# A change to a kernel

A Trainium2 kernel in Tile. Each change is traced through the code before it is run; then its result is given, and at the end why.

## The inputs

The reference program's inputs, by name, type and shape:

~~~text
x: float32 [3125, 256]
src: int32 [50000]
dst: int32 [50000]
edge_attr_64: float32 [50000, 64]
edge_type_16: int32 [50000]
edge_weight: float32 [50000]
edge_weight1: float32 [50000, 1]
node_type_100: int32 [3125]
node_vec1: float32 [3125, 1]
L0_gnn_weight: float32 [16, 256, 256]
L0_ffn_router_w: float32 [8, 256]
L0_ffn_w1: float32 [8, 256, 256]
L0_ffn_b1: float32 [8, 256]
L0_ffn_w2: float32 [8, 256, 256]
L0_ffn_b2: float32 [8, 256]
L1_gnn_embed_table: float32 [100, 256]
L1_gnn_W_dist: float32 [64, 256]
L1_gnn_b_dist: float32 [256]
L1_gnn_W_comb: float32 [512, 256]
L1_gnn_b_comb: float32 [256]
L1_ffn_attention_mask: float32 [8, 1, 1, 128]
L1_ffn_wr: float32 [256, 1]
L1_ffn_br: float32 [1]
L1_ffn_w1: float32 [256, 1024]
L1_ffn_b1: float32 [1024]
L1_ffn_w2: float32 [1024, 256]
L1_ffn_b2: float32 [256]
L2_gnn_W_self: float32 [256, 256]
L2_gnn_W_func: float32 [256, 256]
L2_gnn_W_att: float32 [1, 576]
L2_ffn_gate_w: float32 [256, 16]
L2_ffn_gate_b: float32 [16]
L2_ffn_w1: float32 [16, 256, 512]
L2_ffn_b1: float32 [16, 512]
L2_ffn_w2: float32 [16, 512, 256]
L2_ffn_b2: float32 [16, 256]
L2_ffn_gamma: float32 [256]
L2_ffn_beta: float32 [256]
L3_gnn_W_proj: float32 [256, 256]
L3_gnn_b_proj: float32 [256]
L3_gnn_W_l: float32 [256, 256]
L3_gnn_b_l: float32 [256]
L3_gnn_W_r: float32 [256, 256]
L3_gnn_gamma: float32 [256]
L3_gnn_beta: float32 [256]
L3_ffn_gamma: float32 [256]
L3_ffn_beta: float32 [256]
L3_ffn_Wr: float32 [256, 8]
L3_ffn_br: float32 [8]
L3_ffn_W1: float32 [8, 256, 512]
L3_ffn_b1: float32 [8, 512]
L3_ffn_W2: float32 [8, 512, 256]
L3_ffn_b2: float32 [8, 256]
~~~

## The kernel

This version passes the check below. Parts that the changes do not touch are left out, as marked.

~~~python
import math
from contextlib import ExitStack, contextmanager
import concourse.bass as bass
import concourse.tile as tile
from concourse import mybir
from concourse._compat import with_exitstack
from concourse.masks import make_identity
F32 = mybir.dt.float32
BF16 = mybir.dt.bfloat16
I32 = mybir.dt.int32
AF = mybir.ActivationFunctionType
OP = mybir.AluOpType
# ... lines 13 to 16 left out
P = 128
N = 3125
NT = 25
NP = NT * P
NV = N - (NT - 1) * P
D = 256
E = 50000
EP = 125
ET = 400
# ... lines 26 to 34 left out
GT = 5
# ... lines 36 to 38 left out
TN = 126
TV = N - (NT - 1) * TN
NX = NT * TN
GN = 6
GC = TN // GN
# ... lines 44 to 46 left out
EPAD = E + NPAD * P
F_SRC, F_CODE, F_NORM, F_DST, F_CUT, F_W0, F_W1, F_EID = range(8)
# ... lines 49 to 69 left out
def tile_gnn_ffn(ctx: ExitStack, tc: tile.TileContext, a: dict, out: bass.AP):
    nc = tc.nc
    per = ctx.enter_context(tc.tile_pool(name="per", bufs=1))
    small = ctx.enter_context(tc.tile_pool(name="small", bufs=2))
    dram = ctx.enter_context(tc.tile_pool(name="dram", bufs=1, space=DRAM))
# ... lines 75 to 77 left out
    def psums(**bufs):
        with tc.tile_pool(name="psum", bufs=1, space=PSUM) as p:
# ... lines 80 to 83 left out
    def ps(tag, shape):
        return banks["pool"].tile(shape, F32, name=tag, tag=tag, bufs=banks["bufs"][tag])
    flip = [0]
    def evac(dst, src):
        flip[0] ^= 1
        if flip[0]:
            nc.scalar.copy(dst, src)
        else:
            nc.vector.tensor_copy(dst, src)
# ... lines 93 to 98 left out
    def gather(dst, table, idx):
        return nc.gpsimd.indirect_dma_start(
            out=dst, out_offset=None, in_=table, in_offset=bass.IndirectOffsetOnAxis(ap=idx, axis=0))
# ... lines 102 to 104 left out
    def scatter(table, idx, src, group):
        st = put(table, idx, src)
        tc.declare_no_dep(st.ins, group=group, reason="each row has one place")
        tc.add_to_no_dep_group(group, st.ins)
    ident = per.tile([P, P], F32, name="ident")
    ones = per.tile([P, P], F32, name="ones")
    upper = per.tile([P, P], F32, name="upper")
    iota_f = per.tile([P, P], F32, name="iota_f")
    iota_p = per.tile([P, 1], F32, name="iota_p")
# ... lines 114 to 120 left out
    has = per.tile([P, NT], F32, name="has")
# ... lines 122 to 130 left out
    def flat(v):
        return v.rearrange("(p t) -> p t", p=EP)
    nc.gpsimd.memset(ones, 1.0)
    make_identity(nc, ident)
    nc.gpsimd.iota(iota_f, pattern=[[1, P]], base=0, channel_multiplier=0,
                   allow_small_or_imprecise_dtypes=True)
    nc.gpsimd.iota(iota_p, pattern=[[0, 1]], base=0, channel_multiplier=1,
                   allow_small_or_imprecise_dtypes=True)
    nc.gpsimd.affine_select(out=upper, in_=ones, compare_op=OP.is_gt, fill=0.0, base=0,
# ... lines 140 to 144 left out
    nc.vector.tensor_single_scalar(valid, iota_p, float(NV), op=OP.is_lt)
    def rsq_steps(s, key, v, n, pool, pre="rs_", bufs=2):
        m = v.shape[0]
        ve = pool.tile([P, n], F32, name=f"{pre}v{n}", bufs=bufs)[:m]
        r = pool.tile([P, n], F32, name=f"{pre}r{n}", bufs=bufs)[:m]
        q = pool.tile([P, n], F32, name=f"{pre}q{n}", bufs=bufs)[:m]
        s[key] = r
        nc.vector.tensor_scalar_add(ve, v, LN_EPS)
        yield
        nc.vector.tensor_scalar(q.bitcast(I32), ve.bitcast(I32), 1, None, op0=OP.arith_shift_right)
        yield
        nc.vector.tensor_scalar(r.bitcast(I32), q.bitcast(I32), -1.0, float(0x5F3759DF), op0=OP.mult, op1=OP.add)
        yield
        for _ in range(3):
            nc.vector.scalar_tensor_tensor(q, r, -0.5, r, op0=OP.mult, op1=OP.mult)
            yield
            nc.vector.tensor_tensor(q, q, ve, op=OP.mult)
            yield
            nc.vector.scalar_tensor_tensor(r, q, 1.5, r, op0=OP.add, op1=OP.mult)
            yield
    def rsqrt(v, n, pool=small, bufs=2):
        s = {}
        for _ in rsq_steps(s, "r", v, n, pool, bufs=bufs):
            pass
        return s["r"]
    def ln(dst, src, n, gamma=None, beta=None):
        m = src.shape[0]
        st = small.tile([P, n, 6], F32, name=f"ln_st{n}")[:m]
        mv = small.tile([P, n, 2], F32, name=f"ln_mv{n}")[:m]
        for t in range(n):
            nc.vector.bn_stats(st[:, t, :], src[:, t, :])
            nc.vector.bn_aggr(mv[:, t, :], st[:, t, :])
        r = rsqrt(mv[:, :, 1], n)
        for t in range(n):
            nc.vector.tensor_scalar(dst[:, t, :], src[:, t, :], mv[:, t, 0:1], r[:, t : t + 1],
# ... lines 180 to 185 left out
    def transpose(dst, src, n, copy=evac):
        for k in range(2):
            pt = ps("tp", [P, n, P])
            for i in range(n):
                nc.tensor.transpose(pt[:, i, :], src[:, i, k * P : (k + 1) * P], ident)
            copy(dst[:, k, :].rearrange("p (i j) -> p i j", j=P), pt)
# ... lines 192 to 196 left out
    def top2_steps(lg, nt, n, pool, comb, res, pre=""):
        h = lg.shape[0]
        io = iota_f[:h, :n].unsqueeze(1).to_broadcast([h, nt, n])
        m = [pool.tile([P, nt], F32, name=f"{pre}t2_m{i}_{nt}")[:h] for i in range(2)]
        oh = [pool.tile([P, nt, n], F32, name=f"{pre}t2_o{i}_{nt}")[:h] for i in range(2)]
        w = pool.tile([P, nt, n], F32, name=f"{pre}t2_w_{nt}")[:h]
        ix = pool.tile([P, nt], F32, name=f"{pre}t2_ix_{nt}")[:h]
        def full(x):
            return x.unsqueeze(2).to_broadcast([h, nt, n])
        for i in range(2):
# ... lines 207 to 214 left out
            nc.vector.tensor_tensor(oh[i], io, full(ix), op=OP.is_equal)
# ... lines 216 to 223 left out
        nc.scalar.activation(d, d, AF.Tanh, scale=0.5)
# ... lines 225 to 236 left out
    def top2(lg, nt, n, pool, comb):
        res = {}
        for _ in top2_steps(lg, nt, n, pool, comb, res):
            pass
        return res["oh"], res["w"]
    rec2 = dram.tile([E + P, 2], F32, name="rec2")
    dsr = dram.tile([EP + 1, ET], F32, name="dsr")
    md = dram.tile([5, EPAD], F32, name="md")
    md2 = dram.tile([3, EPAD], F32, name="md2")
    tab = dram.tile([NX, 2 * D], F32, name="tab")
    ex = dram.tile([NX, 2 * D], F32, name="ex")
    tabr = dram.tile([NX, VW], F32, name="tabr")
    tab2 = dram.tile([NP, ZW], F32, name="tab2")
    xg2, yg2, xg3, yg3 = ([dram.tile([places(n, c) + (k[0] == "x") * 2 * P * (c[1] - c[0]), D], F32, name=f"{k}_{i}") for i, c in enumerate(ch)]
                          for k, n, ch in (("xg2", 16, CH2), ("yg2", 16, CH2), ("xg3", 8, CH3), ("yg3", 8, CH3)))
    def split(pool, dsti, pre):
# ... lines 253 to 256 left out
        nc.vector.tensor_scalar(hii, dsti, 7, None, op0=OP.arith_shift_right)
        nc.vector.tensor_copy(hif, hii)
        nc.vector.tensor_copy(dstf, dsti)
        nc.vector.scalar_tensor_tensor(lof, hif, -128.0, dstf, op0=OP.mult, op1=OP.add)
        return hif, lof, dstf
    def onehots(eb, hif, lof, b):
# ... lines 263 to 265 left out
        nc.vector.tensor_tensor(oh, iota_f[:EP, :32].unsqueeze(1).to_broadcast([EP, BT, 32]),
                                hif[:, s].unsqueeze(2).to_broadcast([EP, BT, 32]), op=OP.is_equal)
        nc.vector.tensor_tensor(ol, iota_f[:EP, :].unsqueeze(1).to_broadcast([EP, BT, P]),
                                lof[:, s].unsqueeze(2).to_broadcast([EP, BT, P]), op=OP.is_equal)
        return oh, ol
    def before_nodes(pool, eb, hif, lof, pre):
# ... lines 272 to 283 left out
        pt = ps("tp", [P, 32])
        nc.tensor.transpose(pt, degr, ident[:32, :32])
        nc.vector.tensor_copy(deg, pt)
        pb = ps("tp", [P, 2, 32])
        nc.tensor.matmul(pb[:, 0, :], upper, deg, start=True, stop=True)
        nc.tensor.matmul(pb[:, 1, :], ones, deg, start=True, stop=True)
        nc.vector.tensor_copy(tot, pb[:, 1, :])
        nc.vector.tensor_tensor_scan(run, ones[:, :32], tot, 0.0, op0=OP.mult, op1=OP.add)
        nc.vector.tensor_sub(run, run, tot)
        nc.vector.tensor_tensor(beg, run, pb[:, 0, :], op=OP.add)
        return beg
    w1st = ctx.enter_context(ExitStack())
    wb = w1st.enter_context(tc.tile_pool(name="wb", bufs=1))
    wrel = wb.tile([P, 2, 16, D], F32, name="w_rel")
    wd = wb.tile([65, D], F32, name="w_d")
    mixI = wb.tile([P, NT], I32, name="mixI")
    startF = wb.tile([P, NT], F32, name="startF")
    unsorted = wb.tile([P, 1], F32, name="unsorted")
    prest = w1st.enter_context(ExitStack())
    pp = prest.enter_context(tc.tile_pool(name="pre", bufs=1))
    pb = prest.enter_context(tc.tile_pool(name="pre2", bufs=2))
    prest.enter_context(psums(tp=2, mm=2))
    dsti = pp.tile([EP, ET], I32, name="dsti")
    nc.sync.dma_start(dsti, flat(a["dst"]))
    d1 = pp.tile([EP, ET], I32, name="fl_d1")
    dn = a["dst"]
# ... lines 310 to 319 stand in the diff
        t = pp.tile([EP, ET], dt, name="e_" + name)
        nc.scalar.dma_start(t, flat(a[name]))
        return t
    srci = edge_in("src", I32)
    typi = edge_in("edge_type_16", I32)
    xs0 = []
    for i in range(5):
        xg = pp.tile([P, 5, D], F32, name=f"n_x{i}")
        t = 5 * i
        m = 5 if i < 4 else 4
        if i == 4:
            nc.gpsimd.memset(xg[:, 4, :], 0.0)
            nc.sync.dma_start(xg[:TV, 4, :], a["x"][(NT - 1) * TN :, :])
        nc.sync.dma_start(xg[:TN, :m], a["x"][t * TN : (t + m) * TN, :].rearrange("(t p) d -> p t d", p=TN))
        xs0.append(xg)
        if i == 0:
            wgt = edge_in("edge_weight", F32)
            norm = edge_in("edge_weight1", F32)
    nc.scalar.dma_start(wd[0:1, :], a["L1_gnn_b_dist"])
    nc.scalar.dma_start(wd[1:65, :], a["L1_gnn_W_dist"])
    eid = pp.tile([EP, ET], F32, name="e_eid")
    nc.gpsimd.iota(eid, pattern=[[1, ET]], base=0, channel_multiplier=ET, allow_small_or_imprecise_dtypes=True)
    none = pp.tile([1, ET], F32, name="e_none")
    nc.gpsimd.memset(none, -1.0)
# ... lines 344 to 367 stand in the diff
    col = pp.tile([P, 4], F32, name="q_col")
    stt = nc.vector.scalar_tensor_tensor
    nc.vector.tensor_scalar(col, iota_f[:, 1:5], float(GC), None, op0=OP.mult)
    nc.vector.tensor_scalar(col, col, iota_p, None, op0=OP.is_le, op1=OP.add, accum_out=fld)
    stt(grp, fld, -float(GC), iota_p, op0=OP.mult, op1=OP.add)
    nc.vector.tensor_scalar(off, fld, float(EPAD), None, op0=OP.mult)
    pf = ps("tp", [P, P])
    nc.tensor.transpose(pf, grp.to_broadcast([P, P]), ident)
    sel = wb.tile([P, R1], F32, name="q_sel")
    nc.vector.tensor_scalar(sel, pf[:, :R1], iota_p, None, op0=OP.is_equal)
    node = wb.tile([P, NT], F32, name="q_node")
# ... lines 379 to 384 stand in the diff
        with tc.tile_pool(name="srt", bufs=1) as ep, tc.tile_pool(name="srt2", bufs=2) as eb, \
                psums(acc=1, mm=2, tp=1):
            room = wrel.rearrange("p k r d -> p (k r d)")[:EP]
            cols = room[:, : 8 * ET].rearrange("p (t q) -> p t q", q=8)
            lower = ep.tile([P, P], F32, name="lower")
            nc.gpsimd.affine_select(out=lower, in_=ones, compare_op=OP.is_gt, fill=0.0, base=0,
                                    pattern=[[-1, P]], channel_multiplier=1)
            for v, q in ((srci, Q_SRC), (typi, Q_TYP), (wgt, Q_W), (norm, Q_W1), (dsti, Q_DST)):
                nc.vector.tensor_copy(cols[:, :, q], v)
            for q in (Q_EW, RW - 1):
                nc.vector.memset(cols[:, :, q], 0.0)
            nc.vector.tensor_copy(cols[:, :, Q_EID], eid)
            a3 = bcast(a["L2_gnn_W_att"][:, 2 * D :], 64, ep, "s_a3")
            hif, lof, dstf = split(ep, dsti, "s_")
            beg = before_nodes(ep, eb, hif, lof, "s_")
            pt = ps("tp", [32, P])
            nc.tensor.transpose(pt, beg, ident)
# ... lines 402 to 404 left out
            cnt = eb.tile([32, P], F32, name="s_cnt")
            nc.tensor.matmul(pc, ident[:32, :32], begr, start=True, stop=False, skip_group_check=True)
            nc.scalar.copy(cnt, pc)
            dstt = a["dst_t"]
            attr = a["edge_attr_64"].rearrange("(p t) d -> p t d", p=EP)
            for b in range(ET // BT):
                s = slice(b * BT, (b + 1) * BT)
                n = BT * EP
                row = eb.tile([P, n], I32, name="s_row")
                nc.sync.dma_start(row, bass.AP(tensor=dstt.tensor, offset=dstt.offset + b * n, ap=[[0, P], [1, n]]))
                rhi = eb.tile([32, n], I32, name="s_rhi", bufs=1)
                nc.vector.tensor_scalar(rhi, row[:32], 7, None, op0=OP.arith_shift_right)
                oht = eb.tile([32, n], F32, name="s_oht", bufs=1)
                nc.vector.tensor_scalar(oht, rhi, iota_p[:32], None, op0=OP.is_equal)
                oh, ol = onehots(eb, hif, lof, b)
                before = eb.tile([EP, 2, BT], F32, name="s_before")
                junk = eb.tile([EP, P], F32, name="s_junk")
                for i in range(BT):
                    j = b * BT + i
                    e = slice(i * EP, (i + 1) * EP)
                    pg = ps("mm", [EP, P])
                    nc.tensor.matmul(pg, oht[:, e], cnt, start=True, stop=True)
                    nc.vector.scalar_tensor_tensor(junk, iota_f[:EP, :], lof[:, j : j + 1], pg, op0=OP.is_equal,
                                                   op1=OP.mult, accum_out=before[:, 0, i : i + 1])
                    nc.vector.scalar_tensor_tensor(junk[:, :EP], row[:EP, e], dstf[:, j : j + 1], lower[:EP, :EP],
                                                   op0=OP.is_equal, op1=OP.mult, accum_out=before[:, 1, i : i + 1])
                    if j < ET - 1:
                        nc.tensor.matmul(pc, oh[:, i, :], ol[:, i, :], start=False, stop=False,
                                         skip_group_check=True)
                        cnt = eb.tile([32, P], F32, name="s_cnt")
                        nc.scalar.copy(cnt, pc)
# ... lines 436 to 441 left out
                nc.vector.tensor_tensor(prod, at, a3[:EP].unsqueeze(1).to_broadcast([EP, BT, 64]), op=OP.mult)
# ... lines 443 to 453 left out
            for v, q in ((srci, Q_SRC), (typi, Q_TYP), (wgt, Q_W), (norm, Q_W1), (dsti, Q_DST), (ews, Q_EW),
                         (eid, Q_EID)):
# ... lines 456 to 458 left out
    dstf = pp.tile([EP, ET], F32, name="e_dstf")
    nc.vector.tensor_copy(dstf, dsti)
    nc.sync.dma_start(dsr[1:, :], dstf)
    nc.sync.dma_start(dsr[:1, :], none)
    nc.sync.dma_start(flat(md[F_DST, :E]), dstf)
    pf = ps("tp", [P, EP])
    nc.tensor.transpose(pf, dstf[:, 0:1].to_broadcast([EP, P]), ident[:EP, :EP])
    first = wb.tile([P, EP], F32, name="first")
    nc.vector.tensor_copy(first, pf)
    class Search:
        def __init__(self, pool, bufs, m, node, begin, pre):
            self.pool, self.bufs, self.m, self.node, self.begin, self.pre = pool, bufs, m, node, begin, pre
            self.row = pool.tile([P, NT], F32, name=pre + "row")
            self.rowi = pool.tile([P, NT], I32, name=pre + "rowi")
            self.rows = {}
        def heads(self, t):
            junk = self.bufs.tile([P, EP], F32, name="q_heads")
            nc.vector.tensor_scalar(junk, first, self.node[:, t : t + 1], None, op0=OP.is_lt, op1=OP.add,
                                    accum_out=self.row[:, t : t + 1])
        def places(self, s):
            row = self.row[:, s]
            nc.vector.tensor_scalar(row, row, 1.0, None, op0=OP.max)
            nc.vector.tensor_copy(self.rowi[:, s], row)
            nc.vector.tensor_scalar(row, row, float(ET), -float(ET), op0=OP.mult, op1=OP.add)
        def fetch(self, t):
            self.rows[t] = self.bufs.tile([P, ET], F32, name="q_rows", bufs=2)
            gather(self.rows[t][: self.m], dsr, self.rowi[: self.m, t : t + 1])
        def count(self, t):
            r = self.rows.pop(t)
            m = self.m
            nc.vector.tensor_scalar(r[:m], r[:m], self.node[:m, t : t + 1], None, op0=OP.is_lt, op1=OP.add,
                                    accum_out=self.begin[:m, t : t + 1])
            nc.vector.tensor_add(self.begin[:m, t : t + 1], self.begin[:m, t : t + 1], self.row[:m, t : t + 1])
    find = Search(wb, wb, GC, node, startF, "q_")
# ... lines 493 to 498 stand in the diff
    code = pp.tile([EP, ET], F32, name="e_code")
    stt(code, dstf, 16.0, typi, op0=OP.mult, op1=OP.add)
# ... lines 501 to 506 stand in the diff
    nc.vector.tensor_single_scalar(lt, wgt, CUTOFF, op=OP.is_lt)
    nc.vector.tensor_scalar(ci, wgt, 1.0 / (2 * CUTOFF), None, op0=OP.mult)
# ... lines 509 to 537 stand in the diff
            for g in list(gens):
                try:
                    next(g)
                except StopIteration:
                    gens.remove(g)
    def starts(t, n, pf):
        nc.tensor.matmul(pf[:R1, :n], sel[:GC, :], startF[:GC, t : t + n], start=True, stop=True)
        nc.vector.tensor_scalar(mixI[:R1, t : t + n], pf[:R1, :n], off[:R1], None, op0=OP.add)
    def meta_load(t, pool):
        m = pool.tile([R1, P], F32, name="m_m", bufs=2)
        gather(m, words(md), mixI[:R1, t : t + 1])
# ... lines 549 to 577 stand in the diff
            w[name] = dst
            nc.scalar.dma_start(dst, src)
        def rows(m, name):
            k, n = m.shape
# ... lines 582 to 587 stand in the diff
        yield
        w["01"] = pool.tile([P, 8, 2, 256], F32, name="w_01")
        w["02"] = pool.tile([P, 8, 2, 256], F32, name="w_02")
        for e in range(8):
            nc.scalar.dma_start(w["01"][:, e], a["L0_ffn_w1"][e].rearrange("(k p) f -> p k f", p=P))
            yield
            nc.scalar.dma_start(w["02"][:, e], a["L0_ffn_w2"][e].rearrange("(f p) d -> p f d", p=P))
            yield
        loads("c", *rows(a["L1_gnn_W_comb"], "c"))
        yield
        nc.scalar.dma_start(wfa[:, :, :D], a["L2_gnn_W_func"].rearrange("(k p) n -> p k n", p=P))
        loads("bc", pool.tile([P, D], F32, name="w_bc"), same(a["L1_gnn_b_comb"], D))
        loads("wr", pool.tile([P, D], F32, name="w_wr"), same(a["L1_ffn_wr"], D))
        yield
    def first_zeros():
        exv = ex.rearrange("(p r) d -> p (r d)", p=TN)
        for c in range(0, NT * 2 * D, ET):
            nc.sync.dma_start(exv[:, c : c + ET], zero[:TN])
            yield
        nc.sync.dma_start(tab2[NX:, :], zero[: NP - NX, :ZW])
        nc.sync.dma_start(rec2[E:, :], zero[:, :2])
        for f in range(3):
            nc.sync.dma_start(md2[f, E:].rearrange("(p c) -> p c", c=P), zero[:NPAD, :P])
# ... lines 611 to 618 left out
    def beyond(eb, pt):
        with tc.If(nc.values_load(ovf_i[:1, :1], min_val=0, max_val=1) > 0):
            of = eb.tile([8, 1], F32, name="o_of", bufs=1)
            oi = eb.tile([8, 1], I32, name="o_oi", bufs=1)
            nc.vector.tensor_scalar(of, iota_p[:8], float(EPAD), None, op0=OP.mult)
            with tc.For_i(0, -(-E // P), 1):
# ... lines 625 to 634 left out
                gather(m[:5], words(md), oi[:5])
                gather(m2[:3], words(md2), oi[:3])
                nc.tensor.transpose(pt[:, 0, :5], m[:5], ident[:5, :5])
                nc.tensor.transpose(pt[:, 0, 5:8], m2[:3], ident[:3, :3])
                nc.vector.tensor_copy(mt, pt[:, 0, :8])
                nc.vector.tensor_scalar(dst, mt[:, F_DST : F_DST + 1], float(NX - 1), None, op0=OP.min)
                stt(typ, mt[:, F_DST : F_DST + 1], -16.0, mt[:, F_CODE : F_CODE + 1], op0=OP.mult, op1=OP.add)
                nc.vector.tensor_copy(ix[:, 0:1], mt[:, F_SRC : F_SRC + 1])
                nc.vector.tensor_copy(ix[:, 1:2], mt[:, F_EID : F_EID + 1])
                nc.vector.tensor_copy(ix[:, 2:3], dst)
                nc.vector.memset(at1, 1.0)
                gather(xe, tab, ix[:, 0:1])
                gather(at1[:, 1:], a["edge_attr_64"], ix[:, 1:2])
                for k in range(2):
                    nc.tensor.transpose(pt[:, 0, :P], xe[:, k * P : (k + 1) * P], ident)
                    nc.vector.tensor_copy(xt[:, k, :], pt[:, 0, :P])
                nc.vector.memset(msg, 0.0)
                for r in range(16):
                    for k in range(2):
                        nc.tensor.matmul(pt[:, 1, :], xt[:, k, :], wrel[:, k, r, :], start=(k == 0), stop=(k == 1))
                    nc.vector.tensor_scalar(cf, typ, float(r), mt[:, F_W0 : F_W0 + 1], op0=OP.is_equal, op1=OP.mult)
                    stt(msg[:, :D], pt[:, 1, :], cf, msg[:, :D], op0=OP.mult, op1=OP.add)
                f, same = xt[:65, 1, :], xt[:, 0, :]
                nc.tensor.transpose(pt[:65, 0, :P], at1, ident)
                nc.vector.tensor_copy(f, pt[:65, 0, :P])
                nc.tensor.matmul(pt[:, 1, :], f, wd, start=True, stop=True)
                stt(msg[:, D:], pt[:, 1, :], mt[:, F_W1 : F_W1 + 1], xe[:, D:], op0=OP.mult, op1=OP.mult)
                nc.tensor.transpose(pt[:, 0, :P], dst.to_broadcast([P, P]), ident)
                nc.vector.tensor_scalar(same, pt[:, 0, :P], dst, None, op0=OP.is_equal)
                nc.tensor.matmul(pt.rearrange("p i d -> p (i d)"), same, msg, start=True, stop=True)
                gather(xe, ex, ix[:, 2:3])
                nc.vector.tensor_add(xe, xe, pt.rearrange("p i d -> p (i d)"))
                put(ex, ix[:, 2:3], xe)
    def stage_one(late, cp, eb):
# ... lines 669 to 671 left out
        mts, sis, raw = {}, {}, {0: first_meta}
# ... lines 673 to 677 left out
        def meta(t):
            pt = bank()[:, 0, :R1]
            nc.tensor.transpose(pt, raw.pop(t), ident[:R1, :R1])
# ... lines 681 to 685 left out
            c, d, u = mt[:, F_CODE], mt[:, F_DST], mt[:, F_CUT]
            nc.vector.tensor_scalar_add(d, d, -float(TN * t))
            stt(c, c, -16.0 * TN * t, j96, op0=OP.add, op1=OP.subtract)
# ... lines 689 to 704 left out
        nxt = {"g": 0, "f": 0, "s": 0}
        def fetch_rows():
            k = nxt["g"]
            if k < len(wins):
                nxt["g"] += 1
                t, j = wins[k]
                rows[k] = eb.tile([P, 2 * D], F32, name="g", bufs=G_BUFS)
                gather(rows[k], tab, sis[t][:, j : j + 1])
        def fetch_feats():
            k = nxt["f"]
            if k < len(wins):
                nxt["f"] += 1
                t, j = wins[k]
                feats[k] = eb.tile([65, P], F32, name="f", bufs=F_BUFS)
                v = nc.values_load(mixI[j : j + 1, t : t + 1], engines={EN.SP}, min_val=0, max_val=E)
                nc.sync.dma_start(feats[k], a["attr_t"][:, bass.ds(v, P)])
        def build():
            k = nxt["s"]
            if k < len(wins):
                nxt["s"] += 1
# ... lines 725 to 730 left out
                nc.vector.tensor_scalar(s0, iota_f[:, :GW], m[:, F_CODE, j : j + 1], m[:, F_NORM, j : j + 1],
                                        op0=OP.is_equal, op1=OP.mult)
                nc.vector.tensor_scalar(s1, iota_f[:, a : a + m1], m[:, F_DST, j : j + 1], m[:, F_CUT, j : j + 1],
                                        op0=OP.is_equal, op1=OP.mult)
                sums[k] = s0, s1
        cur = {}
        def window(k):
            t, j = wins[k]
            if not second[k]:
                cur["c"] = ps("c0", [P, 2, D])
            pc, g = cur["c"], rows[k]
# ... lines 742 to 756 left out
        def add_up(t, b):
            if b == 0:
                cur["agg"] = ps("agg", [P, D])
            agg, begun = cur["agg"], b > 0
# ... lines 761 to 773 left out
        def weigh(t, i):
            if i == 0:
                cur["f"] = ps("f0", [P, D])
            for r in (2 * i, 2 * i + 1):
                for h in range(2):
                    nc.tensor.matmul(cur["f"][:TN], aT[:, h, r, :], wrel[:, h, r, :], start=(r == 0 and h == 0),
                                     stop=(r == 15 and h == 1))
            if i == 7:
                x = x_of[t // 2][:TN, t % 2, :]
                nc.vector.tensor_add(x, x, cur["f"][:TN])
# ... lines 784 to 794 left out
        def load_e(q, i):
            n = size(q)
            e = e_of[q, i] = eb.tile([P, 2, D], F32, name=f"e{i}", bufs=1)
            nc.sync.dma_start(e[:TN, :n], rows126(ex, 2 * q, n)[:, :, i * D : (i + 1) * D])
        def flip_rows(n, src, dst, k):
            pt = bank().rearrange("p i d -> p (i d)")[:, : n * TN]
            for i in range(n):
                nc.tensor.transpose(pt[:, i * TN : (i + 1) * TN], src[:TN, i, k * P : (k + 1) * P], ident[:TN, :TN])
            nc.scalar.copy(dst[:, k, : n * TN], pt)
        def norm_steps(n, src, pre, put_):
            s = {}
            st = eb.tile([P, 2, 6], F32, name=pre + "st", bufs=1)[:TN]
            mv = eb.tile([P, 2, 2], F32, name=pre + "mv", bufs=1)[:TN]
            for i in range(n):
                nc.vector.bn_stats(st[:, i, :], src[:, i, :])
            for i in range(n):
                nc.vector.bn_aggr(mv[:, i, :], st[:, i, :])
            yield
            for k, _ in enumerate(rsq_steps(s, "r", mv[:, :n, 1], n, eb, pre, 1)):
                if k % 3 == 2:
                    yield
            nm = eb.tile([P, 2], F32, name=pre + "nm", bufs=1)[:TN, :n]
            stt(nm, mv[:, :n, 0], -1.0, s["r"], op0=OP.mult, op1=OP.mult)
            yield
            for i in range(n):
                put_(i, s["r"][:, i : i + 1], nm[:, i : i + 1])
            yield
        xt_of, comb_of = {}, {}
        def route(q):
# ... lines 824 to 828 left out
            yield from norm_steps(n, x, "a_", lambda i, r, b: nc.scalar.activation(
                xn[:, i, :], x[:, i, :], AF.Identity, bias=b, scale=r))
# ... lines 831 to 845 left out
            for k, _ in enumerate(top2_steps(lg[:TN, :n], n, 8, cp, comb[:TN, :n], {})):
# ... lines 847 to 850 left out
            for i in range(n):
                nc.tensor.transpose(pt[:8, i, :], comb[:TN, i, :], ident[:TN, :TN])
# ... lines 853 to 861 left out
        def experts(q):
# ... lines 863 to 865 left out
            for e in range(9):
# ... lines 867 to 869 left out
                if e < 8:
                    h = eb.tile([P, 2, 2 * TN], F32, name="b_h0", bufs=2)
                    for i in range(2):
# ... lines 873 to 876 left out
                        nc.scalar.activation(h[:, i, : n * TN], ph, AF.Gelu,
                                             bias=w["b01"][:, 2 * e + i : 2 * e + i + 1])
                        yield
                if last is not None:
                    for i in range(n):
# ... lines 882 to 885 left out
                        stt(x[:TN, i, :], py, comb_of[q][:TN, i, e - 1 : e], x[:TN, i, :], op0=OP.mult, op1=OP.add)
                        yield
                last = h
        def combine(q):
# ... lines 890 to 895 left out
            steps = norm_steps(n, x, "c_", lambda i, r, b: nc.scalar.activation(
                xn[:, i, :], x[:, i, :], AF.Identity, bias=b, scale=r))
# ... lines 898 to 916 left out
            nc.vector.tensor_tensor(x, x, w["bc"][:TN].unsqueeze(1).to_broadcast([TN, n, D]), op=OP.add)
            yield
            v = eb.tile([P, 2 * VW], F32, name="v", bufs=1)[:TN].rearrange("p (i d) -> p i d", i=2)
            yield from norm_steps(n, x, "c_", lambda i, r, b: nc.scalar.activation(
                v[:, i, V_M:], x[:, i, :], AF.Identity, bias=b, scale=r))
# ... lines 922 to 924 left out
            steps = norm_steps(n, y, "c_", lambda i, r, b: nc.scalar.activation(
                v[:, i, V_N : V_N + D], v[:, i, V_X : V_X + D], AF.Identity, bias=b, scale=r))
            for i in range(n):
                junk = eb.tile([P, D], F32, name="junk", bufs=1)
                t = 2 * q + i
                m = TV if t == NT - 1 else TN
                stt(junk[:m], v[:m, i, V_M:], 1.0, w["wr"][:m], op0=OP.mult, op1=OP.mult,
                    accum_out=wt[:m, t : t + 1])
# ... lines 933 to 948 left out
            nc.sync.dma_start(rows126(tab2, 2 * q, n), z[:TN, :n])
            nc.sync.dma_start(rows126(tabr, 2 * q, n), v[:, :n])
            yield
        class Flow:
            PARTS = ((route, 22, 25), (experts, 32, 56), (combine, 34, 52))
            def __init__(self, q):
                self.q, self.part, self.gen = q, 0, None
# ... lines 956 to 988 left out
        for _ in range(2):
            build()
        for _ in range(F_BUFS):
            fetch_feats()
        for _ in range(G_BUFS):
# ... lines 994 to 1027 left out
        for _ in bg:
            pass
    def background(eb, bank):
        def flatb():
            return bank().rearrange("p i d -> p (i d)")
        def tp(width):
# ... lines 1034 to 1085 left out
        for i in range(2):
# ... lines 1087 to 1091 left out
            for k in range(2):
                junk = eb.tile([P, D], F32, name="w_junk", bufs=1)
# ... lines 1094 to 1157 left out
        nc.tensor.matmul(pk, ones, cum, start=True, stop=True)
# ... lines 1159 to 1161 left out
        nc.vector.tensor_tensor_scan(base, ones, tot, 0.0, op0=OP.mult, op1=OP.add)
# ... lines 1163 to 1166 left out
        nxt = chosen(0)
        for t in range(NT):
            sel, nxt = nxt, (chosen(t + 1) if t + 1 < NT else None)
# ... lines 1170 to 1198 left out
        nxt = both(0)
        yield
        for t0 in range(0, NT, 5):
# ... lines 1202 to 1210 left out
        nc.vector.tensor_single_scalar(has, degR, 0.0, op=OP.is_gt)
# ... lines 1212 to 1247 left out
    with tc.tile_pool(name="late", bufs=1) as late, tc.tile_pool(name="cp", bufs=1) as cp, \
            tc.tile_pool(name="eb", bufs=2) as eb, psums(c0=2, pw=2, agg=1, f0=1, w=2):
# ... lines 1250 to 1271 left out
    with tc.tile_pool(name="f1", bufs=1) as fp, tc.tile_pool(name="f1b", bufs=2) as fb, psums(mm=3, y=3, tp=2):
# ... lines 1273 to 1281 left out
            pt = ps("tp", [P, n])
# ... lines 1283 to 1285 left out
        junk = fp.tile([P, NT], F32, name="f_junk")
# ... lines 1287 to 1290 left out
        nc.vector.tensor_scalar(junk, wtb, 0.0, None, op0=OP.is_ge, op1=OP.add, accum_out=c1)
# ... lines 1292 to 1298 left out
        for sh in range(28, -1, -4):
# ... lines 1300 to 1305 left out
            cnt = fp.tile([P, 16], F32, name="f_cnt")
# ... lines 1307 to 1310 left out
            nc.vector.tensor_scalar(pick16[:, :n], total(cnt[:, :n], n, "f_t"), kk, None, op0=OP.is_ge, op1=OP.add,
                                    accum_out=c1)
# ... lines 1313 to 1327 left out
        with tc.If(tie > 0):
            with tc.tile_pool(name="f1t", bufs=1) as tp_:
                row = tp_.tile([P, NX], F32, name="f_row")
# ... lines 1331 to 1338 left out
                    pt = ps("tp", [P, P])
                    nc.tensor.transpose(pt, wtb[:, t : t + 1].to_broadcast([P, P]), ident)
                    nc.vector.tensor_copy(row[:, t * TN : (t + 1) * TN], pt[:, :TN])
                for t in range(NT):
                    w_ = wtb[:, t : t + 1]
                    nc.vector.tensor_scalar(less, row[:, :N], w_, None, op0=OP.is_gt, op1=OP.add,
                                            accum_out=cn[:, t, 0:1])
# ... lines 1346 to 1352 left out
        pm = ps("tp", [P, 2, NT])
# ... lines 1354 to 1375 left out
        nc.vector.tensor_tensor(oh, oh, pick.unsqueeze(2).to_broadcast([P, NT, KB]), op=OP.mult)
# ... lines 1377 to 1394 left out
                ph = ps("mm", [P, n * P])
# ... lines 1396 to 1428 left out
        for j in range(len(jobs) + 2):
            nxt = blocks_of(*jobs[j]) if j < len(jobs) else None
# ... lines 1431 to 1440 left out
    def turned(dst, src, scale=None, bias=None):
        m = src.shape[0]
        pt = ps("tp", [P, 512])[:, : 2 * P].rearrange("p (k c) -> p k c", k=2)
# ... lines 1444 to 1447 left out
        else:
            for k in range(2):
                nc.scalar.activation(dst[:, k, :], pt[:, k, :m], AF.Identity, bias=bias[:, k : k + 1],
                                     scale=scale[:, k : k + 1])
# ... lines 1452 to 1472 left out
    class Plan:
# ... lines 1474 to 1490 left out
        def run(self, until=None, rings=()):
            while self.chains:
# ... lines 1493 to 1507 left out
                start, _, engine, c = min((b for b in best if b[0] <= first + 0.05), key=lambda b: (b[3][0], b[3][1], b[0], b[1]))
# ... lines 1509 to 1526 left out
    def turned_steps(TP, dst, src, f, us, scale=None, bias=None, which=("ACT",)):
# ... lines 1528 to 1530 left out
        pt = ps("tp", [P, 512])[:, : 2 * P].rearrange("p (k c) -> p k c", k=2)
# ... lines 1532 to 1534 left out
        for k in range(1 if scale is None else 2):
# ... lines 1536 to 1538 left out
            elif plan[0].on == "ACT":
                nc.scalar.activation(dst[:, k, :], pt[:, k, :m], AF.Identity, bias=bias[:, k : k + 1],
                                     scale=scale[:, k : k + 1])
# ... lines 1542 to 1547 left out
    def norm_steps(dst, src, n, pool, pre, ready, twice=False, which=("ACT",)):
        st = pool.tile([P, GT, 6], F32, name=pre + "st", bufs=1)
        mv = pool.tile([P, GT, 2], F32, name=pre + "mv", bufs=1)
        nm = pool.tile([P, GT], F32, name=pre + "nm", bufs=1)
# ... lines 1552 to 1582 left out
                xf = yield from turned_steps(R["tp"], xt, src[:, i, :], ready[i], us, *args, **kw)
# ... lines 1584 to 1597 left out
    class Experts:
        def __init__(self, key, n, act, chunks, pool, xg, yg, scale=None, bias=None):
# ... lines 1600 to 1631 left out
        def route(self, c, t0, g, lg, f, residual, R, pre="ro_"):
# ... lines 1633 to 1666 left out
            mx, q, pf = small_("mx", [1]), small_("q", [2, GT])[:, :, :g], small_("pf", [2, GT])[:, :, :g]
# ... lines 1668 to 1709 left out
                pt = ps("tp", [P, 512])[:n, :P]
# ... lines 1711 to 1758 left out
        def run(self, c, R):
            pool, (_, _, m, k) = self.pool, self.chunks[c]
            cols = m * k
            def turn(e):
# ... lines 1763 to 1767 left out
                for q in range(2):
                    f = yield "PE", 0.13 * k, (xl, R["tp"])
                    free = R["tp"].take()
                    pt = ps("tp", [P, 512])
# ... lines 1772 to 1776 left out
                    if self.scale is not None:
                        nc.scalar.activation(xt[:, q, :], pt[:, :cols], AF.Identity, bias=self.bias[:, q : q + 1],
                                             scale=self.scale[:, q : q + 1])
# ... lines 1780 to 1793 left out
                    ph = ps("mm", [P, 512])[:, :cols]
# ... lines 1795 to 1820 left out
        def rest(self, tiles):
            n, pool = self.n, self.pool
            pt = ps("tp", [P, 512])
# ... lines 1824 to 1829 left out
            with tc.If(nc.values_load(ovi[:1, :1], min_val=0, max_val=1) > 0):
                ec = pool.tile([P, 1], F32, name="ro_ec")
                nc.vector.memset(ec, 0.0)
                with tc.For_i(0, n, 1):
                    row = pool.tile([P, 1], I32, name="ro_row")
# ... lines 1835 to 1848 left out
                            ph = ps("mm", [P, 512])[:, :P]
# ... lines 1850 to 1876 left out
    with tc.tile_pool(name="g2", bufs=2) as gp, \
            tc.tile_pool(name="w2", bufs=1) as wp, psums(tp=2, mm=2, y=1, u=2, pu=1):
# ... lines 1879 to 1950 left out
        def attend():
            for t in order2:
# ... lines 1953 to 1955 left out
                f = yield from turned_steps(R["tp"], xt, xn, xin[t], 0.36)
# ... lines 1957 to 1965 left out
                nm = gp.tile([P, 1], F32, name="g_nm")
# ... lines 1967 to 2011 left out
        def table3(tiles, pre, before, after):
            yield None, 0.0, (before,)
            t0, g = tiles[0], len(tiles)
# ... lines 2015 to 2028 left out
                f = yield from turned_steps(R["tp"], xt, XN[:, t, :], ready[i], 0.36, which=("ACT", "DVE"))
# ... lines 2030 to 2064 left out
    with tc.tile_pool(name="w3", bufs=1) as wp:
# ... lines 2066 to 2072 left out
        with tc.tile_pool(name="g3", bufs=2) as gp, psums(tp=3, mm=4):
# ... lines 2074 to 2088 left out
            def stats(t):
                h = NV if t == NT - 1 else P
                for i in range(2):
                    nc.vector.bn_stats(bs[:, i, t, :], Y[:, i, t * P : t * P + h])
# ... lines 2093 to 2108 left out
                        py = ps("mm", [P, P])
# ... lines 2110 to 2116 left out
        mv = wp.tile([P, 2, 2], F32, name="c_mv")
# ... lines 2118 to 2121 left out
        nm = wp.tile([P, 2], F32, name="c_nm")
        stt(nm, mv[:, :, 0], -1.0, ga, op0=OP.mult, op1=OP.mult)
        nc.vector.tensor_add(be, be, nm)
        with tc.tile_pool(name="f3", bufs=1) as fp, psums(tp=2, mm=2, y=2, u=2):
# ... lines 2126 to 2133 left out
            def route3(c, t0, g, pre, before, after):
# ... lines 2135 to 2137 left out
                for t in range(t0, t0 + g):
                    yn = fp.tile([P, 2, P], F32, name=pre + "yn", bufs=2)
                    f = yield "ACT", 0.85, ()
                    for k in range(2):
                        nc.scalar.activation(yn[:, k, :], Y[:, k, t * P : (t + 1) * P], AF.Identity,
                                             bias=be[:, k : k + 1], scale=ga[:, k : k + 1])
# ... lines 2144 to 2230 left out
~~~

## The check

Each version is built for the chip and then run in the instruction-level simulator with its race detector on. The run must end, and the outputs must be finite and agree with the reference within bounds. A version can fail by a data race, a semaphore race, a deadlock, NaN or inf, wrong values, a read of memory that it has not written, or a refusal by the build. The simulator fills memory that was never written with NaN and refuses most reads of bytes that still belong to an earlier tile. Tile gives a tile its slot at its first write; tiles of one tag take their slots in the order in which the code first writes them, while other ready work may be reordered; a deadlock over slots is found when the kernel is built. The race detector takes semaphore waits and drains, with what follows from them, as order. Queue order serves between TensorE's matmuls and transposes, except in the row-tile case below; on another engine it does not order a compute instruction's write after an earlier compute instruction's read, whatever the distance. It also counts as data races, when nothing orders them, two engines on one PSUM bank and 32-partition quadrant, reads included; two matmuls from different row tiles of one tiling mode into one bank and quadrant; and two Pool instructions in which different Q7 cores both read or both write the same 16 partitions, the cores being counted from each operand's start partition. A wait on an engine's compute instruction covers its earlier compute instructions. Most reads of SBUF or PSUM bytes last written under another tensor's name are refused, padding included.

## Change 1, to the kernel above

~~~diff
--- before.py
+++ after.py
@@ -310,10 +310,16 @@
     nc.vector.memset(d1, N)
     nc.sync.dma_start(d1[: EP - 1, :], dn[1 : 1 + (EP - 1) * ET].rearrange("(p t) -> p t", t=ET))
     nc.sync.dma_start(d1[EP - 1 :, : ET - 1], dn[1 + (EP - 1) * ET :].rearrange("(p t) -> p t", p=1))
+    junk = pp.tile([EP, ET], F32, name="fl_junk")
+    cnt = pp.tile([EP, 1], F32, name="fl_cnt")
+    nc.vector.scalar_tensor_tensor(junk, dsti, 0.0, d1, op0=OP.add, op1=OP.is_gt, accum_out=cnt)
+    pf = ps("tp", [P, 1])
+    nc.tensor.matmul(pf, ones[:EP, :], cnt, start=True, stop=True)
+    nc.vector.tensor_scalar(unsorted, pf, 1.0, None, op0=OP.min)
+    uns_i = wb.tile([1, 1], I32, name="uns_i")
+    nc.vector.tensor_copy(uns_i, unsorted[:1, :])
     zi = pp.tile([TN, NT], I32, name="l_z")
-    emb = pp.tile([100, D], F32, name="l_emb")
     nc.scalar.dma_start(zi, a["node_type_100"])
-    nc.scalar.dma_start(emb, a["L1_gnn_embed_table"])
     def rows126(table, t, n):
         return table[t * TN : (t + n) * TN, :].rearrange("(t p) d -> p t d", p=TN)
     def edge_in(name, dt):
@@ -344,24 +350,6 @@
     pads = pp.tile([NPAD, 5, P], F32, name="e_pads")
     for f in range(5):
         nc.gpsimd.memset(pads[:, f, :], float({F_DST: DPAD, F_CODE: 16 * DPAD}.get(f, 0)))
-    zf = pp.tile([TN, NT], F32, name="l_zf")
-    nc.vector.tensor_copy(zf, zi)
-    ohz = pp.tile([100, NX], F32, name="l_oh")
-    for t in range(0, NT, 4):
-        n = min(4, NT - t)
-        pt = ps("tp", [P, 4, TN])
-        for i in range(n):
-            nc.tensor.transpose(pt[:100, i, :], zf[:, t + i : t + i + 1].to_broadcast([TN, 100]), ident[:TN, :TN])
-        nc.vector.tensor_scalar(ohz[:, t * TN : (t + n) * TN], pt[:100, :n].rearrange("p i j -> p (i j)"),
-                                iota_p[:100], None, op0=OP.is_equal)
-    junk = pp.tile([EP, ET], F32, name="fl_junk")
-    cnt = pp.tile([EP, 1], F32, name="fl_cnt")
-    nc.vector.scalar_tensor_tensor(junk, dsti, 0.0, d1, op0=OP.add, op1=OP.is_gt, accum_out=cnt)
-    pf = ps("tp", [P, 1])
-    nc.tensor.matmul(pf, ones[:EP, :], cnt, start=True, stop=True)
-    nc.vector.tensor_scalar(unsorted, pf, 1.0, None, op0=OP.min)
-    uns_i = wb.tile([1, 1], I32, name="uns_i")
-    nc.vector.tensor_copy(uns_i, unsorted[:1, :])
     off = wb.tile([P, 1], F32, name="q_off")
     grp = pp.tile([P, 1], F32, name="q_grp")
     fld = pp.tile([P, 1], F32, name="q_fld")
@@ -379,6 +367,11 @@
     six = wb.tile([P, 1], F32, name="q_six")
     nc.vector.tensor_scalar(six, iota_p, float(GN), None, op0=OP.mult)
     nc.vector.tensor_scalar(node, iota_f[:, :NT], float(TN), six, op0=OP.mult, op1=OP.add)
+    trow = [pp.tile([P, 5, 2 * D], F32, name=f"n_row{i}") for i in range(5)]
+    def species(t):
+        gather(trow[t // 5][:TN, t % 5, D:], a["L1_gnn_embed_table"], zi[:, t : t + 1])
+    for t in range(5):
+        species(t)
     uns = nc.values_load(uns_i[:1, :1], min_val=0, max_val=1)
     with tc.If(uns > 0):
         rec = dram.tile([E, RW], F32, name="rec")
@@ -493,6 +486,8 @@
     for t in range(2):
         find.heads(t)
     find.places(slice(0, 2))
+    for t in range(5, 8):
+        species(t)
     for t in range(2):
         find.fetch(t)
     nc.vector.tensor_copy(srcf, srci)
@@ -501,6 +496,8 @@
     nc.sync.dma_start(flat(md[F_SRC, :E]), srcf)
     nc.sync.dma_start(flat(md[F_CODE, :E]), code)
     nc.sync.dma_start(flat(md[F_NORM, :E]), norm)
+    nc.sync.dma_start(flat(md2[F_EID - 5, :E]), eid)
+    nc.sync.dma_start(md[:, E:].rearrange("f (p c) -> p f c", c=P), pads)
     lt = pp.tile([EP, ET], F32, name="e_lt")
     cu = pp.tile([EP, ET], F32, name="e_cu")
     ci = pp.tile([EP, ET], I32, name="e_ci")
@@ -509,29 +506,27 @@
     stt(cu, ci, -2 * CUTOFF, wgt, op0=OP.mult, op1=OP.add)
     nc.scalar.activation(cu, cu, AF.Abs)
     nc.scalar.activation(cu, cu, AF.Sin, bias=half_pi[:EP], scale=-math.pi / CUTOFF)
-    def stats(i, s):
-        xg = xs0[i]
-        for k in range(5):
-            nc.vector.bn_stats(s["st"][:, k, :], xg[:TN, k, :])
-            yield
-            if k:
-                nc.vector.bn_aggr(s["mv"][:, k - 1, :], s["st"][:, k - 1, :])
-                yield
-        nc.vector.bn_aggr(s["mv"][:, 4, :], s["st"][:, 4, :])
-    def start_norm(i):
-        return {k: pb.tile([P, 5] + ([w] if w else []), F32, name="n_" + k, bufs=2)[:TN]
-                for k, w in (("st", 6), ("mv", 2), ("nm", 0))}
-    def finish(i, s):
-        stt(s["nm"], s["mv"][:, :, 0], -1.0, s["r"], op0=OP.mult, op1=OP.mult)
-        row = pb.tile([P, 5, 2 * D], F32, name="n_row", bufs=3)
-        for k in range(5):
-            t = 5 * i + k
-            pe = ps("mm", [P, D])
-            nc.tensor.matmul(pe[:TN], ohz[:, t * TN : (t + 1) * TN], emb, start=True, stop=True)
-            nc.scalar.activation(row[:TN, k, :D], xs0[i][:TN, k, :], AF.Identity, bias=s["nm"][:TN, k : k + 1],
-                                 scale=s["r"][:TN, k : k + 1])
-            evac(row[:TN, k, D:], pe[:TN])
-        nc.sync.dma_start(rows126(tab, 5 * i, 5), row[:TN])
+    mv = pp.tile([P, NT, 2], F32, name="n_mv")[:TN]
+    def stats(t0, t1):
+        for t in range(t0, t1):
+            st = pb.tile([P, 6], F32, name="n_st", bufs=4)[:TN]
+            nc.vector.bn_stats(st, xs0[t // 5][:TN, t % 5, :])
+            yield
+            nc.vector.bn_aggr(mv[:, t, :], st)
+            yield
+    def norms(t0, t1, rs, shared):
+        nm = pb.tile([P, NT], F32, name="n_nm")[:TN, : t1 - t0]
+        stt(nm, mv[:, t0:t1, 0], -1.0, rs["r"], op0=OP.mult, op1=OP.mult)
+        for t in range(t0, t1):
+            i, k = t // 5, t % 5
+            r, b = rs["r"][:, t - t0 : t - t0 + 1], nm[:, t - t0 : t - t0 + 1]
+            x, y = xs0[i][:TN, k, :], trow[i][:TN, k, :D]
+            if shared and k % 2:
+                nc.vector.tensor_scalar(y, x, r, b, op0=OP.mult, op1=OP.add)
+            else:
+                nc.scalar.activation(y, x, AF.Identity, bias=b, scale=r)
+            if k == 4:
+                nc.sync.dma_start(rows126(tab, 5 * i, 5), trow[i][:TN])
     def weave(a, b):
         gens = [a, b]
         while gens:
@@ -549,29 +544,28 @@
         return m
     srt = wb.tile([P, 1], F32, name="srt")
     nc.vector.tensor_scalar(srt, unsorted, -1.0, 1.0, op0=OP.mult, op1=OP.add)
-    cur = start_norm(0)
-    for _ in stats(0, cur):
+    part = 10
+    for _ in stats(0, part):
         pass
-    nc.sync.dma_start(md[:, E:].rearrange("f (p c) -> p f c", c=P), pads)
-    for i in range(5):
-        nxt = start_norm(i + 1) if i < 4 else None
-        weave(rsq_steps(cur, "r", cur["mv"][:, :, 1], 5, pb), stats(i + 1, nxt) if nxt else iter(()))
-        if i == 0:
-            nc.vector.tensor_scalar(cu, cu, 1.0, 0.5, op0=OP.add, op1=OP.mult)
-            nc.vector.tensor_mul(cu, cu, lt)
-            nc.vector.tensor_scalar(lt, cu, srt[:EP], None, op0=OP.mult)
-            nc.sync.dma_start(flat(md[F_CUT, :E]), lt)
-        finish(i, cur)
-        if i == 0:
-            for t in range(2):
-                find.count(t)
-            starts(0, 2, ps("tp", [P, 2]))
-            first_meta = meta_load(0, wb)
-        cur = nxt
+    rs = {}, {}
+    weave(rsq_steps(rs[0], "r", mv[:, :part, 1], part, pb), stats(part, part + 5))
+    norms(0, part, rs[0], False)
+    for t in range(2):
+        find.count(t)
+    starts(0, 2, ps("tp", [P, 2]))
+    first_meta = meta_load(0, wb)
+    for t in range(8, NT):
+        species(t)
+    nc.vector.tensor_scalar(cu, cu, 1.0, 0.5, op0=OP.add, op1=OP.mult)
+    nc.vector.tensor_mul(cu, cu, lt)
+    nc.vector.tensor_scalar(lt, cu, srt[:EP], None, op0=OP.mult)
+    nc.sync.dma_start(flat(md[F_CUT, :E]), lt)
     nc.sync.dma_start(flat(md2[F_W1 - 5, :E]), cu)
-    nc.sync.dma_start(flat(md2[F_EID - 5, :E]), eid)
-    nc.scalar.dma_start(wrel[:, 0], a["L0_gnn_weight"][:, :P, :].rearrange("r p o -> p r o"))
-    nc.scalar.dma_start(wrel[:, 1], a["L0_gnn_weight"][:, P:, :].rearrange("r p o -> p r o"))
+    for _ in stats(part + 5, NT):
+        pass
+    for _ in rsq_steps(rs[1], "r", mv[:, part:, 1], NT - part, pb):
+        pass
+    norms(part, NT, rs[1], True)
     prest.close()
     def late_weights(pool, w):
         def loads(name, dst, src):
@@ -582,6 +576,9 @@
             return pool.tile([P, k // P, n], F32, name="w_" + name), m.rearrange("(k p) n -> p k n", p=P)
         def same(src, n):
             return bass.AP(tensor=src.tensor, offset=src.offset, ap=[[0, P], [1, n]])
+        for k in range(2):
+            nc.scalar.dma_start(wrel[:, k], a["L0_gnn_weight"][:, k * P : (k + 1) * P, :].rearrange("r p o -> p r o"))
+            yield
         loads("rw0", *rows(a["L0_ffn_router_w"], "rw0"))
         loads("b01", pool.tile([P, 16], F32, name="w_b01"), a["L0_ffn_b1"])
         loads("b02", pool.tile([8, D], F32, name="w_b02"), a["L0_ffn_b2"])
~~~

### Trace

1. The diff in order.
 - Hunk 1: the sortedness count (`fl_junk`, `fl_cnt`, one `tp` PSUM tile, `unsorted`, `uns_i`) moves up, and `emb` goes.
 - Hunk 2: `zf`, `ohz` and the one-hot transposes go.
 - Hunk 3: five `n_row{i}` tiles and `species(t)` are added, a Pool gather from the embedding table. Trips 0 to 4 run before the `If`.
 - Hunk 4: `species` 5 to 7 run before the `find.fetch` calls.
 - Hunk 5: the `md2[F_EID - 5]` and `md[:, E:]` stores move up.
 - Hunk 6: `stats` and `norms` are rewritten over one `n_mv` tile.
 - Hunk 7: the per-group loop becomes two parts. The `cu` block, the `F_CUT` store and `meta_load` change places, and the `wrel` loads leave.
 - Hunk 8: the `wrel` loads enter `late_weights`, each followed by a `yield`.

2. Hunk 1: is every operand written before its read? `d1` gets its memset and two DMAs just above. `dsti` is loaded at its creation, and `ones` is memset in the head. `unsorted` belongs to `wb`, which is open. The matmul takes K=125 and N=1 into a `tp` tile, which VectorE then reads. Every access is a tile access, so the ordering is derived. This closes.

3. Hunk 3: are gather shape and index sound? The destination `trow[t // 5][:TN, t % 5, D:]` is [126, 256], and `zi[:, t : t + 1]` is [126, 1] int32, filled by the scalar-queue DMA. For t=0 it is row tile 0 column 0, for t=12 tile 2 column 2, for t=24 tile 4 column 4. Trips 0–4, 5–7 and 8–24 cover all 25 once. Row indices of the padding nodes come from the host input, which is not printed. The source is DRAM and the destination SBUF, issued from Pool; the Trainium skill assigns indirect DMA to that engine.

4. Space in `pre`: five tiles of 5·512·4 = 10240 B make 51200 B. Removed are three `n_row` buffers (30720 B), `ohz` at 3150·4 = 12600 B, `emb` at 1024 B and `zf` at 100 B, 44444 B in all. The growth is about 6.8 KB per partition. Several pools and constants, `BT` among them, are left out, so no total can be formed.

5. Hunk 6, run by hand. With t=0, `st` is [126, 6], `bn_stats` reads `xs0[0][:TN, 0, :]`, and `bn_aggr` writes `mv[:, 0, :]`. The last trip, t=24, reads `xs0[4][:TN, 4, :]`, memset whole and then loaded on 101 rows, so all 126 rows are written. `part` = 10: `stats(0, 10)`, then the weave with 10 to 14, then 15 to 24. `mv[:, :10, 1]` and `mv[:, 10:, 1]` (15 columns) are complete before each `rsq_steps` reads them. `n_st` rotates over 4 buffers, each released by its `bn_aggr`.

6. `norms(0, 10, rs[0], False)`: `nm` is [126, 10] and `rs["r"]` is [126, 10], set by the first step of the generator. `b` and `r` are [126, 1]. At t=4 the store of `trow[0]` follows five gathers and five activations, and at t=9 that of `trow[1]` would need `species` 5 to 9.

7. When are columns 8 and 9 of that range gathered? `species(8)` and `species(9)` stand in `for t in range(8, NT)`, which comes after `norms(0, part, rs[0], False)`. At t=9 (`k == 4`, i=1) the line `nc.sync.dma_start(rows126(tab, 5 * i, 5), trow[i][:TN])` is issued on `trow[1]`, whose columns so far gathered are t=5, 6, 7. So `trow[1][:TN, 3:5, D:]` has no writer before this store in program order. Tile derives the later gathers as writes after that read, so the store goes first and sends never-written SBUF bytes to `tab` rows 8·126 to 10·126, columns 256 to 511. No later line stores `trow[1]` again: the second call `norms(part, NT, ...)` covers i = 2 to 4 only. This is a definite fault.

8. Does the moved `meta_load` meet the same trouble? Before, the `i == 0` branch stored `flat(md[F_CUT, :E])` ahead of `first_meta = meta_load(0, wb)`. Now `meta_load(0, wb)` comes first, and `nc.sync.dma_start(flat(md[F_CUT, :E]), lt)` follows the `species` loop.

9. Does that gather touch field 4? `col` holds 21, 42, 63, 84 and `fld` counts those at or below the partition, 0 to 4; `off` is `fld` times EPAD, and `mixI` adds it. Groups with `fld` 4 index `md[F_CUT]`. `R1` is not printed, but stage one takes `mt[:, F_CUT]` from the transposed `raw[0]`, which is `first_meta`, so field 4 is among the rows. The only printed writer of `md[F_CUT, :E]` is the later store; the pads fill only columns from E on. The gather therefore also reads never-written DRAM, and the store becomes a write after it.

10. Hunk 5: `pads` is memset in hunk 2's context and `eid` by iota, so the earlier stores have their sources. `md` fields 0 to 3 and the pads are all stored ahead of `meta_load`. No new question remains there.

11. Hunk 8: `wrel` is read by `weigh` and `beyond`. Its loads are now the first two steps of the `late_weights` generator. The lines that step the generator are left out, so whether they precede the first `weigh` in program order cannot be settled here. The slot stays in `wb`, so the bytes keep one name.

12. PSUM and race check: the `mm` tag loses its users in `pre`, and the `tp` users stay in code order with VectorE readers. ScalarE and VectorE share `trow` tiles on different columns, which the per-tile tracking orders where they overlap.

13. Ranking. Two reads come before their only writers on every schedule: the store of `trow[1]` before `species(8)` and `species(9)`, and the gather of `md[F_CUT]` before its store. The first is met earlier in program order. The bytes were never written, so the expected stop is a read of unwritten memory. The same bytes as NaN, carried through `tab` into the messages, are the alternative form. The forecast is a failure through unwritten memory.

Verdict before the run: it reads memory that it has not written, or goes out of bounds (chance of passing: 3 in 100).

### Result

The version produced NaN or inf.

~~~text
NonfiniteError: md_100 has 2688 nan elements, 20% of the runs that the gather moves
~~~

## Trying a fix

Step 9 found this fault: 2688 elements are 21 rows (`GC`) of 128 words in `md`, those of `F_CUT`, and 20% is one field of five. The `cu` block and its store must precede `meta_load`. Step 7's gap at `species(8)` and `species(9)` is closed too.

~~~diff
--- before.py
+++ after.py
@@ -550,15 +550,17 @@
     rs = {}, {}
     weave(rsq_steps(rs[0], "r", mv[:, :part, 1], part, pb), stats(part, part + 5))
+    for t in range(8, part):
+        species(t)
     norms(0, part, rs[0], False)
+    nc.vector.tensor_scalar(cu, cu, 1.0, 0.5, op0=OP.add, op1=OP.mult)
+    nc.vector.tensor_mul(cu, cu, lt)
+    nc.vector.tensor_scalar(lt, cu, srt[:EP], None, op0=OP.mult)
+    nc.sync.dma_start(flat(md[F_CUT, :E]), lt)
     for t in range(2):
         find.count(t)
     starts(0, 2, ps("tp", [P, 2]))
     first_meta = meta_load(0, wb)
-    for t in range(8, NT):
+    for t in range(part, NT):
         species(t)
-    nc.vector.tensor_scalar(cu, cu, 1.0, 0.5, op0=OP.add, op1=OP.mult)
-    nc.vector.tensor_mul(cu, cu, lt)
-    nc.vector.tensor_scalar(lt, cu, srt[:EP], None, op0=OP.mult)
-    nc.sync.dma_start(flat(md[F_CUT, :E]), lt)
     nc.sync.dma_start(flat(md2[F_W1 - 5, :E]), cu)
     for _ in stats(part + 5, NT):
~~~

All five `md` fields and their pads are now stored before the first gather, and Tile makes the gather wait for them. `trow[1]` has all five gathers before its store; columns 10 to 24 are gathered before the second `norms`. No tile or byte is added. The open risk is the `wrel` load in `late_weights`: whether its first two steps run before the first `weigh` rests on left-out lines, likely so. Chance of passing: 85 in 100.

The patched version passed the check.

The run confirms that the patch, whose two moves were tested only together, passes the check; the patched version was not run on a chip. It cures both faults. It gives up the place of the `cu` block and the `F_CUT` store behind `meta_load`. Gathers 8 and 9 could also have joined the loop over 5 to 7. The `wrel` remark guesses at left-out lines.

## Why change 1 failed

Tile takes order from the code: a writer that stands after a read becomes a write after that read, and nothing makes the read wait for it. Here the check shows such a read, the gather from `md`, through its NaN fill. Before the change, the `F_CUT` store stood ahead of `meta_load` in the `i == 0` branch.

The same rule holds for `trow[1]`: every column has to be written before the line that stores the tile. Before the change, `finish` filled both halves of `row` ahead of its store. A chip would be harmed: the gather would fetch whatever DRAM held, and `F_CUT` values scale `s1` for the windows of tile 0 (not run).

The trace in hindsight. The forecast was right that unwritten memory is read; the check reports it as NaN. Steps 8 and 9 hold the reported cause, yet step 13 put another first.

Step 13, "The first is met earlier in program order": that holds for the order of the code, but it did not decide which pair is reported. Step 13, "carried through `tab` into the messages": the NaN was found in what the gather itself moves from `md`.

The second fault, steps 6 and 7, stands in the code. No run shows it alone, and the patched version lacks it.

Step 9 inferred field 4 without `R1`; the reported share bears it out. Step 4 recounts to 51200 − 44444 = 6756 B, but the three removed `n_row` buffers stood in `pre2`, not in `pre`, and the changed `n_st`, `n_mv`, `n_nm` and `rs_` tiles are not counted. Step 11 rests on left-out lines, and the patched version passes with the `wrel` loads where hunk 8 put them.

To carry over. When a change moves or adds a read ahead of other code, or a writer behind it, list the DRAM fields and tile columns that the read takes and find the writer of each earlier in the code, because Tile turns a later writer into a write after the read.
